# A change to a kernel

A Trainium2 kernel in Tile for eight cores. Each change is traced through the code before it is run; then its result is given, and at the end why.

## The kernel

This version passes the check below.

~~~python
import numpy as np
import concourse.bass as bass
from concourse import mybir
BF = mybir.dt.bfloat16
F32 = mybir.dt.float32
ALU = mybir.AluOpType
ACTF = mybir.ActivationFunctionType
P = 128
GROUPS = [list(range(8))]
NCH = 4
EPS = 1e-5
def input_shard_spec():
    full = ("core_a", "core_b", "hbm")
    return {
        "L0_attn_a_x": (("core_a", "core_b"), None, None),
        "L0_attn_a_W_q": (None, "hbm"),
        "L0_attn_a_W_k": (None, "hbm"),
        "L0_attn_a_W_v": (None, "hbm"),
        "L0_ffn_W_exp": (None, full),
        "L0_ffn_b_exp": (full,),
    }
class K:
    pass
def bc(ap, axis, n):
    a = ap.unsqueeze(axis)
    shape = list(a.shape)
    shape[axis] = n
    return a.to_broadcast(shape)
def kernel(tc, ins, outs):
    nc = tc.nc
    out = outs[0]
    x_d = ins["L0_attn_a_x"]
    import contextlib
    st = contextlib.ExitStack()
    with st:
        const = st.enter_context(tc.sbuf_pool(name="const", bufs=1))
        work = st.enter_context(tc.sbuf_pool(name="work", bufs=2))
        ppool = st.enter_context(tc.sbuf_pool(name="ppool", bufs=12))
        ps_s = st.enter_context(tc.psum_pool(name="ps_s", bufs=2))
        ps_o = st.enter_context(tc.psum_pool(name="ps_o", bufs=2))
        ps_p = st.enter_context(tc.psum_pool(name="ps_p", bufs=2))
        pid = nc.partition_id()
        h = nc.vector.snap(pid % 2)
        bp = nc.vector.snap(pid // 2)
        def pp(shape, dt, name):
            return ps_p.tile(shape, dt, tag="pp", name=name)
        x_sb = const.tile([P, 16, 256], BF, name="x_sb")
        xv = x_d[0].rearrange("(n p) f -> p n f", p=P)
        for c in range(NCH):
            nc.sync.dma_start(out=x_sb[:, 4 * c:4 * c + 4, :], in_=xv[:, 4 * c:4 * c + 4, :])
        wqkv = const.tile([P, 3, 2, 128], BF, name="wqkv")
        for i, n in enumerate(("q", "k", "v")):
            nc.scalar.dma_start(out=wqkv[:, i], in_=ins["L0_attn_a_W_" + n][:, :].rearrange("(f p) c -> p f c", p=P))
        wo = const.tile([P, 2, 256], BF, name="wo")
        nc.scalar.dma_start(out=wo[:], in_=ins["L0_attn_a_W_o"][:, :].rearrange("(f p) c -> p f c", p=P))
        rows = const.tile([1, 3, 256], BF, name="rows")
        nc.gpsimd.dma_start(out=rows[:, 0, :], in_=ins["L0_attn_a_b_o"][:].unsqueeze(0))
        nc.gpsimd.dma_start(out=rows[:, 1, :], in_=ins["L0_ffn_b_con"][:].unsqueeze(0))
        nc.gpsimd.dma_start(out=rows[:, 2, :], in_=ins["L0_ffn_down_bias"][:].unsqueeze(0))
        ones1 = const.tile([1, P], BF, name="ones1")
        nc.vector.memset(ones1[:], 1.0)
        identf = const.tile([P, P], F32, name="identf")
        nc.gpsimd.memset(identf[:], 1.0)
        nc.gpsimd.affine_select(out=identf[:], in_=identf[:], pattern=[[-1, P]], compare_op=ALU.is_equal, fill=0.0, base=0, channel_multiplier=1)
        ident = const.tile([P, P], BF, name="ident")
        nc.vector.tensor_copy(out=ident[:], in_=identf[:])
        pm = const.tile([P, 2], F32, name="pm")
        pmi = const.tile([P, 8, 16], F32, name="pmi")
        nc.vector.tensor_copy(out=pmi[:], in_=identf[:].rearrange("p (a c) -> p a c", c=16))
        for e in range(2):
            nc.vector.tensor_reduce(out=pm[:, e:e + 1], in_=pmi[:].rearrange("p (i e) c -> p e i c", e=2)[:, e], axis=mybir.AxisListType.XY, op=ALU.add)
        nhalf = const.tile([P, 8], F32, name="nhalf")
        nc.vector.memset(nhalf[:], -0.5)
        def ln_stats(src_blocks, tagname):
            n = len(src_blocks)
            st_ = work.tile([P, n, 6], F32, tag=tagname + "st", name=tagname + "st")
            mv = work.tile([P, n, 2], F32, tag=tagname + "mv", name=tagname + "mv")
            for i, s in enumerate(src_blocks):
                nc.vector.bn_stats(out=st_[:, i, :], in_=s)
                nc.vector.bn_aggr(out=mv[:, i, :], in_=st_[:, i, :])
            ve = work.tile([P, n], F32, tag=tagname + "ve", name=tagname + "ve")
            rs = work.tile([P, n], F32, tag=tagname + "rs", name=tagname + "rs")
            nc.gpsimd.tensor_scalar(out=ve[:], in0=mv[:, :, 1], scalar1=EPS, scalar2=None, op0=ALU.add)
            nc.gpsimd.tensor_tensor(out=rs[:], in0=ve[:], in1=nhalf[:, 0:n], op=ALU.pow)
            return mv, rs
        def ln_T(src_blocks, dst, tagname):
            n = len(src_blocks)
            mv, rs = ln_stats(src_blocks, tagname)
            xh = work.tile([P, n, 256], BF, tag=tagname + "xh", name=tagname + "xh")
            for i, s in enumerate(src_blocks):
                nc.vector.tensor_scalar(out=xh[:, i, :], in0=s, scalar1=mv[:, i, 0:1], scalar2=rs[:, i:i + 1], op0=ALU.subtract, op1=ALU.mult)
            t = pp([P, 2, n * P], BF, tagname + "tp")
            for f in range(2):
                for i in range(n):
                    nc.tensor.transpose(t[:, f, i * P:(i + 1) * P], xh[:, i, f * P:(f + 1) * P], ident[:])
            nc.vector.tensor_copy(out=dst, in_=t[:])
        KT = const.tile([P, 2048], BF, name="KT")
        VA = const.tile([P, 16, 8, 17], BF, name="VA")
        nc.gpsimd.memset(VA[:], 1.0)
        LR = const.tile([P, 16, 8], F32, name="LR")
        QT = {}
        def qkv(c):
            xT = work.tile([P, 2, 512], BF, tag="xT1", name="xT1")
            ln_T([x_sb[:, 4 * c + i, :] for i in range(4)], xT[:], "l1")
            kp = pp([P, 512], F32, "kp")
            for f in range(2):
                nc.tensor.matmul(kp[:], lhsT=wqkv[:, 1, f, :], rhs=xT[:, f, :], start=f == 0, stop=f == 1)
            nc.vector.tensor_copy(out=KT[:, 512 * c:512 * c + 512], in_=kp[:])
            qp = pp([P, 512], F32, "qp")
            for f in range(2):
                nc.tensor.matmul(qp[:], lhsT=wqkv[:, 0, f, :], rhs=xT[:, f, :], start=f == 0, stop=f == 1)
            for e in range(2):
                q = work.tile([P, 512], BF, tag="q%d" % e, name="q%d" % e)
                nc.vector.tensor_scalar(out=q[:], in0=qp[:], scalar1=pm[:, e:e + 1], scalar2=None, op0=ALU.mult)
                QT[c, e] = q
            vp = pp([P, 4, P], F32, "vp")
            for i in range(4):
                for f in range(2):
                    nc.tensor.matmul(vp[:, i, :], lhsT=xT[:, f, i * P:(i + 1) * P], rhs=wqkv[:, 2, f, :], start=f == 0, stop=f == 1)
            for i in range(4):
                nc.vector.tensor_copy(out=VA[:, 4 * c + i, :, 0:16], in_=vp[:, i, :].rearrange("p (g d) -> p g d", d=16))
        def attention(c):
            ctx = work.tile([P, 4, P], BF, tag="ctx", name="ctx")
            cv = ctx[:].rearrange("p q (i e d) -> p q e i d", e=2, d=16)
            for e in range(2):
                o = ps_o.tile([P, 4, 4, 17], F32, tag="o", name="o")
                first = True
                nkb = 4 * c + 4
                for kb in range(nkb):
                    j = max(0, kb - 4 * c)
                    n = 512 - 128 * j
                    for ip in range(2):
                        s = ps_s.tile([P, 2, 512], F32, tag="s", name="s")
                        for u in range(2):
                            i = 2 * ip + u
                            nc.tensor.matmul(s[:, u, 0:n], lhsT=KT[32 * i:32 * i + 32, kb * P:(kb + 1) * P],
                                             rhs=QT[c, e][32 * i:32 * i + 32, 128 * j:512], start=True, stop=True)
                        p = ppool.tile([P, 2, 512], BF, tag="p", name="p")
                        nc.scalar.activation(out=p[:, :, 0:n], in_=s[:, :, 0:n], func=ACTF.Exp, scale=0.25)
                        if kb >= 4 * c:
                            nc.gpsimd.affine_select(out=p[:, :, 0:P], in_=p[:, :, 0:P], pattern=[[0, 2], [1, P]],
                                                    compare_op=ALU.is_ge, fill=0.0, base=0, channel_multiplier=-1)
                        for u in range(2):
                            i = 2 * ip + u
                            for qb in range(j, 4):
                                nc.tensor.matmul(o[:, qb, i, :], lhsT=p[:, u, (qb - j) * P:(qb - j + 1) * P], rhs=VA[:, kb, 2 * i + e, :],
                                                 start=first, stop=(kb == 4 * c + qb), skip_group_check=True)
                                first = False
                lr = LR[:, 4 * c:4 * c + 4, :].rearrange("p q (i e) -> p q e i", e=2)[:, :, e]
                nc.vector.reciprocal(out=lr, in_=o[:, :, :, 16])
                for qb in range(4):
                    nc.vector.tensor_tensor(out=cv[:, qb, e], in0=o[:, qb, :, 0:16], in1=bc(lr[:, qb], 2, 16), op=ALU.mult)
            return ctx
        def allgather(dst, src):
            with tc.collective(replica_groups=GROUPS, shared_outs=[dst], sems=1) as cc:
                (recv,) = cc.sems
                inc = cc.remote_dma_broadcast_einops(dst, src, remote_sem=recv, repeat="R p f -> S p R f")
                cc.wait_inc(recv, inc, acquire=[dst])
        W = K()
        def setup_weights():
            wexp = const.tile([P, 2, P], BF, name="wexp")
            nc.sync.dma_start(out=wexp[:], in_=ins["L0_ffn_W_exp"][:, :].rearrange("(f p) c -> p f c", p=P))
            bexp = const.tile([P, 1], BF, name="bexp")
            nc.gpsimd.dma_start(out=bexp[:], in_=ins["L0_ffn_b_exp"][:].unsqueeze(1))
            wcon = const.tile([P, 8, 256], BF, name="wcon")
            nc.sync.dma_start(out=wcon[:], in_=ins["L0_ffn_W_con"][:, :].rearrange("(n p) c -> p n c", p=P))
            upb = const.tile([P, 8], BF, name="upb")
            nc.gpsimd.dma_start(out=upb[:], in_=ins["L0_ffn_up_bias"][:].rearrange("(n p) -> p n", p=P))
            wb = {}
            w3 = {}
            for nm in ("up", "down"):
                wd = ins["L0_ffn_%s_weights" % nm]
                t = const.tile([P, 7, 256], BF, name="wb_" + nm)
                src = wd[0:7, bass.ds(pid * 64, 64), :, :].rearrange("s n o i -> s (n o i)")
                nc.gpsimd.dma_start(out=t[:], in_=src.partition_broadcast(P))
                wb[nm] = t
                t3 = const.tile([P, 3, 4, 4], BF, name="w3_" + nm)
                nc.sync.dma_start(out=t3[:], in_=wd[7:10].rearrange("s (n p) o i -> p s n (o i)", p=P))
                w3[nm] = t3
            def tbuild(nm, eng, down):
                cur = identf
                for i in (reversed(range(7)) if down else range(7)):
                    s = 2 ** i
                    n = 64 // s
                    w = wb[nm][:, i, :].rearrange("p (n s o i) -> p n s o i", n=n, s=s, o=2)
                    nxt = work.tile([P, P], F32, tag="tb" + nm, name="tb" + nm)
                    m0 = work.tile([P, P], F32, tag="tm0" + nm, name="tm0" + nm)
                    m1 = work.tile([P, P], F32, tag="tm1" + nm, name="tm1" + nm)
                    y = cur[:].rearrange("p (n t s) -> p n t s", n=n, t=2)
                    for t in range(2):
                        ov = [m0, m1]
                        for k in range(2):
                            wk = w[:, :, :, k, t] if down else w[:, :, :, t, k]
                            eng.tensor_tensor(out=ov[k][:].rearrange("p (n t s) -> p n t s", n=n, t=2)[:, :, t, :], in0=wk, in1=y[:, :, k, :], op=ALU.mult)
                    eng.tensor_tensor(out=nxt[:], in0=m0[:], in1=m1[:], op=ALU.add)
                    cur = nxt
                r = const.tile([P, P], BF, name="T" + nm)
                eng.tensor_copy(out=r[:], in_=cur[:])
                return r
            Tu = tbuild("up", nc.vector, False)
            Td = tbuild("down", nc.gpsimd, True)
            def mbuild(nm):
                w3v = w3[nm]
                X = const.tile([P, 2, 2, 2, 2, 2], F32, name="X" + nm)
                M = const.tile([P, 2, 2, 2, 2, 4], F32, name="M" + nm)
                w7 = w3v[:, 0].rearrange("p (a2 a1) (o i) -> p a2 a1 o i", a2=2, o=2)
                w8 = w3v[:, 1].rearrange("p (a2 b0) (o i) -> p a2 b0 o i", a2=2, o=2)
                w9 = w3v[:, 2].rearrange("p (b1 b0) (o i) -> p b1 b0 o i", b1=2, o=2)
                for a2 in range(2):
                    for b0 in range(2):
                        for b1 in range(2):
                            nc.gpsimd.tensor_tensor(out=X[:, a2, b0, b1], in0=w7[:, a2, :, b0, :], in1=bc(w8[:, a2, b0, b1, :], 2, 2), op=ALU.mult)
                for b2_ in range(2):
                    for b1 in range(2):
                        for b0 in range(2):
                            nc.gpsimd.tensor_tensor(out=M[:, b2_, b1, b0], in0=X[:, :, b0, b1].rearrange("p a2 a1 a0 -> p a2 (a1 a0)"),
                                                    in1=bc(w9[:, b1, b0, b2_, :], 2, 4), op=ALU.mult)
                return M[:].rearrange("p a b c d e -> p (a b c) (d e)")
            Mu = mbuild("up")
            Md = mbuild("down")
            gmine = const.tile([P, 516], BF, name="gmine")
            nc.vector.memset(gmine[:, 512:516], 0.0)
            wt = pp([P, 256], BF, "wt")
            for f in range(2):
                nc.tensor.transpose(wt[:, f * P:(f + 1) * P], wexp[:, f, :], ident[:])
            wexpT = const.tile([P, 256], BF, name="wexpT")
            nc.vector.tensor_copy(out=wexpT[:], in_=wt[:])
            w1 = pp([P, 257], F32, "w1")
            nc.tensor.matmul(w1[:, 0:256], lhsT=Tu[:], rhs=wexpT[:], start=True, stop=True)
            nc.tensor.matmul(w1[:, 256:257], lhsT=Tu[:], rhs=bexp[:], start=True, stop=True)
            nc.vector.tensor_copy(out=gmine[:, 0:256], in_=w1[:, 0:256])
            nc.vector.tensor_copy(out=gmine[:, 512:513], in_=w1[:, 256:257])
            mdk = const.tile([P, 8], F32, name="mdk")
            nc.gpsimd.tensor_copy(out=mdk[:].unsqueeze(2), in_=Md[:, :, bass.ds(pid, 1)])
            z = const.tile([P, 256], F32, name="z0")
            nc.vector.tensor_scalar(out=z[:], in0=wcon[:, 0, :], scalar1=mdk[:, 0:1], scalar2=None, op0=ALU.mult)
            for b in range(1, 8):
                z2 = const.tile([P, 256], F32 if b < 7 else BF, name="z%d" % b)
                nc.vector.scalar_tensor_tensor(out=z2[:], in0=wcon[:, b, :], scalar=mdk[:, b:b + 1], in1=z[:], op0=ALU.mult, op1=ALU.add)
                z = z2
            wc = pp([P, 256], F32, "wc")
            nc.tensor.matmul(wc[:], lhsT=Td[:], rhs=z[:], start=True, stop=True)
            nc.vector.tensor_copy(out=gmine[:, 256:512], in_=wc[:])
            G = const.tile([P, 8, 516], BF, name="G")
            allgather(G[:], gmine[:])
            W.G = G
            bt = const.tile([P, 8, 8], F32, name="bt")
            nc.vector.tensor_tensor(out=bt[:], in0=Mu, in1=bc(G[:, :, 512], 1, 8), op=ALU.mult)
            bs = const.tile([P, 8], F32, name="bs")
            nc.vector.tensor_reduce(out=bs[:], in_=bt[:], axis=mybir.AxisListType.X, op=ALU.add)
            W.bup = const.tile([P, 8], F32, name="bup")
            nc.vector.tensor_tensor(out=W.bup[:], in0=bs[:], in1=upb[:], op=ALU.add)
            W.up = const.tile([P, 2, 1024], BF, name="Wup")
            for g in range(2):
                D = const.tile([P, 8, 4, P], BF, tag="D", name="D")
                for bi in range(8):
                    for bo in range(4):
                        nc.gpsimd.tensor_scalar(out=D[:, bi, bo, :], in0=ident[:], scalar1=Mu[:, 4 * g + bo, bi:bi + 1], scalar2=None, op0=ALU.mult)
                for f in range(2):
                    wp_ = pp([P, 512], F32, "wpp")
                    for bi in range(8):
                        nc.tensor.matmul(wp_[:], lhsT=G[:, bi, f * P:(f + 1) * P], rhs=D[:, bi], start=bi == 0, stop=bi == 7)
                    nc.vector.tensor_copy(out=W.up[:, f, 512 * g:512 * g + 512], in_=wp_[:])
            W.brow = const.tile([1, 2, 256], BF, name="brow")
            nc.vector.tensor_copy(out=W.brow[:], in_=rows[:, 1:3, :])
        def setup_rwkv():
            raw = const.tile([P, 3, 2, 256], BF, name="raw")
            for i, n in enumerate(("Wr", "Wv", "Wo")):
                nc.sync.dma_start(out=raw[:, i], in_=ins["L0_attn_b_" + n][:, :].rearrange("(f p) c -> p f c", p=P))
            cols = const.tile([P, 3, 2], BF, name="cols")
            for i, n in enumerate(("time_decay", "time_mix_v", "time_mix_r")):
                nc.gpsimd.dma_start(out=cols[:, i], in_=ins["L0_attn_b_" + n][:].rearrange("(f p) -> p f", p=P))
            rT = const.tile([P, 2, 256], BF, name="rT")
            oT = const.tile([P, 2, 256], BF, name="oT")
            for dst, i in ((rT, 0), (oT, 2)):
                t = pp([P, 2, 256], BF, "rwT")
                for f in range(2):
                    for g in range(2):
                        nc.tensor.transpose(t[:, f, g * P:(g + 1) * P], raw[:, i, g, f * P:(f + 1) * P], ident[:])
                nc.vector.tensor_copy(out=dst[:], in_=t[:])
            vo = const.tile([P, 2, 256], F32, name="vo")
            t = pp([P, 2, 256], F32, "vo_ps")
            for f in range(2):
                for m in range(2):
                    nc.tensor.matmul(t[:, f, :], lhsT=raw[:, 1, m, f * P:(f + 1) * P], rhs=oT[:, m, :], start=m == 0, stop=m == 1)
            nc.vector.tensor_copy(out=vo[:], in_=t[:])
            mixf = const.tile([P, 2, 2, 2], F32, name="mixf")
            nc.vector.tensor_copy(out=mixf[:, 0], in_=cols[:, 1:3])
            nc.vector.tensor_scalar(out=mixf[:, 1], in0=cols[:, 1:3], scalar1=-1.0, scalar2=1.0, op0=ALU.mult, op1=ALU.add)
            W.xp = const.tile([P, 2, 2, 512], BF, name="Wxp")
            for a in range(2):
                for f in range(2):
                    nc.vector.tensor_scalar(out=W.xp[:, a, f, 0:256], in0=rT[:, f, :], scalar1=mixf[:, a, 1, f:f + 1], scalar2=None, op0=ALU.mult)
                    nc.vector.tensor_scalar(out=W.xp[:, a, f, 256:512], in0=vo[:, f, :], scalar1=mixf[:, a, 0, f:f + 1], scalar2=0.5, op0=ALU.mult, op1=ALU.mult)
            td = const.tile([P, 2], F32, name="td")
            nc.scalar.activation(out=td[:], in_=cols[:, 0], func=ACTF.Exp)
            dec = const.tile([P, 2], F32, name="dec")
            nc.scalar.activation(out=dec[:], in_=td[:], func=ACTF.Exp, scale=-1.0)
            W.d = const.tile([P, 2, 256], F32, name="dB")
            W.dp = const.tile([P, 2, 257], F32, name="dP")
            zero = const.tile([P, 256], F32, name="zeros")
            nc.vector.memset(zero[:], 0.0)
            nc.vector.memset(W.dp[:, :, 0:1], 1.0)
            for f in range(2):
                nc.vector.tensor_scalar(out=W.d[:, f, :], in0=zero[:], scalar1=dec[:, f:f + 1], scalar2=None, op0=ALU.add)
                nc.vector.tensor_tensor_scan(out=W.dp[:, f, 1:257], data0=W.d[:, f, :], data1=zero[:], initial=1.0, op0=ALU.mult, op1=ALU.add)
            W.S = const.tile([P, 2, 2], F32, name="Sst")
            nc.vector.memset(W.S[:], 0.0)
        def ffn(xin, tag, out_dt):
            xT = work.tile([P, 2, 256], BF, tag="fT", name="fT")
            ln_T([xin[:, t, :] for t in range(2)], xT[:], "l2")
            hpre = work.tile([P, 8, 256], F32, tag="hpre", name="hpre")
            for g in range(4):
                hp = pp([P, 2, 256], F32, "hp")
                for u in range(2):
                    hb = 2 * g + u
                    for f in range(2):
                        nc.tensor.matmul(hp[:, u, :], lhsT=W.up[:, f, hb * P:(hb + 1) * P], rhs=xT[:, f, :], start=f == 0, stop=f == 1)
                nc.vector.tensor_tensor(out=hpre[:, 2 * g:2 * g + 2, :], in0=hp[:], in1=bc(W.bup[:, 2 * g:2 * g + 2], 2, 256), op=ALU.add)
            gT = work.tile([P, 8, 256], BF, tag="gT", name="gT")
            nc.scalar.activation(out=gT[:], in_=hpre[:], func=ACTF.Gelu)
            yp = pp([P, 2, 256], F32, "yp")
            for t in range(2):
                for hb in range(8):
                    nc.tensor.matmul(yp[:, t, :], lhsT=gT[:, hb, t * P:(t + 1) * P], rhs=W.G[:, hb, 256:512], start=hb == 0, stop=False)
                for r in range(2):
                    nc.tensor.matmul(yp[:, t, :], lhsT=ones1[:], rhs=W.brow[:, r, :], start=False, stop=r == 1)
            xo = work.tile([P, 2, 256], out_dt, tag=tag, name=tag)
            nc.vector.tensor_tensor(out=xo[:], in0=yp[:], in1=xin[:], op=ALU.add)
            return xo
        def post(c, ctx):
            call = work.tile([P, 8, 512], BF, tag="big", name="call")
            allgather(call[:], ctx[:].rearrange("p q c -> p (q c)"))
            co = work.tile([P, 1, 2, 1, 256], BF, tag="co", name="co")
            cvw = call[:].rearrange("p (r s) (hh c) -> p r s hh c", s=2, hh=2)
            nc.vector.tensor_copy(out=co[:], in_=cvw[:, bass.ds(bp, 1), :, bass.ds(h, 1), :])
            cT = pp([P, 2, 256], BF, "cT")
            for s in range(2):
                for t in range(2):
                    nc.tensor.transpose(cT[:, s, t * P:(t + 1) * P], co[:, 0, s, 0, t * P:(t + 1) * P], ident[:])
            cTs = work.tile([P, 2, 256], BF, tag="cTs", name="cTs")
            nc.vector.tensor_copy(out=cTs[:], in_=cT[:])
            ap = pp([P, 2, 256], F32, "ap")
            for t in range(2):
                for s in range(2):
                    nc.tensor.matmul(ap[:, t, :], lhsT=cTs[:, s, t * P:(t + 1) * P], rhs=wo[:, s, :], start=s == 0, stop=False)
                nc.tensor.matmul(ap[:, t, :], lhsT=ones1[:], rhs=rows[:, 0, :], start=False, stop=True)
            x1 = work.tile([P, 2, 256], F32, tag="x1", name="x1")
            nc.vector.tensor_tensor(out=x1[:].unsqueeze(1), in0=ap[:].unsqueeze(1), in1=x_sb[:, 4 * c:4 * c + 4, :].rearrange("p (hh t) f -> p hh t f", hh=2)[:, bass.ds(h, 1)], op=ALU.add)
            x2 = ffn(x1, "x2", F32)
            xT = work.tile([P, 2, 256], BF, tag="rT3", name="rT3")
            ln_T([x2[:, t, :] for t in range(2)], xT[:], "l2")
            sc = work.tile([P, 2, 257], F32, tag="sc", name="sc")
            nc.vector.memset(sc[:, :, 0:1], 0.0)
            for f in range(2):
                nc.vector.tensor_tensor_scan(out=sc[:, f, 1:257], data0=W.d[:, f, :], data1=xT[:, f, :], initial=0.0, op0=ALU.mult, op1=ALU.add)
            E = work.tile([P, 2], F32, tag="E", name="E")
            nc.vector.tensor_copy(out=E[:], in_=sc[:, :, 256])
            Ea = work.tile([P, 8, 2], F32, tag="Ea", name="Ea")
            allgather(Ea[:], E[:])
            E2t = work.tile([P, 1, 2, 2], F32, tag="E2", name="E2")
            nc.vector.tensor_copy(out=E2t[:], in_=Ea[:].rearrange("p (r s) f -> p r s f", s=2)[:, bass.ds(bp, 1)])
            E2 = E2t[:, 0]
            tmp = work.tile([P, 2], F32, tag="ctmp", name="ctmp")
            nc.vector.tensor_tensor(out=tmp[:], in0=W.dp[:, :, 256], in1=W.S[:, 0, :], op=ALU.mult)
            nc.vector.tensor_tensor(out=W.S[:, 1, :], in0=tmp[:], in1=E2[:, 0], op=ALU.add)
            car = work.tile([P, 1, 2], F32, tag="car", name="car")
            nc.vector.tensor_copy(out=car[:], in_=W.S[:, bass.ds(h, 1), :])
            tmp2 = work.tile([P, 2], F32, tag="ctmp2", name="ctmp2")
            nc.vector.tensor_tensor(out=tmp2[:], in0=W.dp[:, :, 256], in1=W.S[:, 1, :], op=ALU.mult)
            nc.vector.tensor_tensor(out=W.S[:, 0, :], in0=tmp2[:], in1=E2[:, 1], op=ALU.add)
            pv = work.tile([P, 2, 256], BF, tag="pv", name="pv")
            for f in range(2):
                nc.vector.scalar_tensor_tensor(out=pv[:, f, :], in0=W.dp[:, f, 0:256], scalar=car[:, 0, f:f + 1], in1=sc[:, f, 0:256], op0=ALU.mult, op1=ALU.add)
            x3 = work.tile([P, 2, 256], F32, tag="x3", name="x3")
            for t in range(2):
                rp = pp([P, 512], F32, "rp")
                for f in range(2):
                    nc.tensor.matmul(rp[:], lhsT=xT[:, f, t * P:(t + 1) * P], rhs=W.xp[:, 0, f, :], start=f == 0, stop=False)
                for f in range(2):
                    nc.tensor.matmul(rp[:], lhsT=pv[:, f, t * P:(t + 1) * P], rhs=W.xp[:, 1, f, :], start=False, stop=f == 1)
                th = work.tile([P, 256], F32, tag="th", name="th")
                nc.scalar.activation(out=th[:], in_=rp[:, 0:256], func=ACTF.Tanh, scale=0.5)
                u = work.tile([P, 256], F32, tag="u", name="u")
                nc.vector.scalar_tensor_tensor(out=u[:], in0=th[:], scalar=1.0, in1=rp[:, 256:512], op0=ALU.add, op1=ALU.mult)
                nc.vector.tensor_tensor(out=x3[:, t, :], in0=u[:], in1=x2[:, t, :], op=ALU.add)
            x4 = ffn(x3, "x4", BF)
            ev = work.tile([P, 8, 512], BF, tag="big", name="ev")
            allgather(ev[:], x4[:].rearrange("p t c -> p (t c)"))
            for bb in range(4):
                ov = out[bb, 512 * c:512 * c + 512, :].rearrange("(r t p) f -> p r t f", r=2, t=2)
                for r in range(2):
                    eng = nc.sync
                    eng.dma_start(out=ov[:, r], in_=ev[:, 2 * bb + r, :].rearrange("p (t f) -> p t f", t=2))
        qkv(0)
        ctxs = {0: attention(0)}
        setup_weights()
        setup_rwkv()
        for c in range(1, NCH):
            qkv(c)
            ctxs[c] = attention(c)
            post(c - 1, ctxs[c - 1])
        post(NCH - 1, ctxs[NCH - 1])
~~~

## The check

Each version is built for the chip and then run in the instruction-level simulator with its race detector on. The run must end, and the outputs must be finite and agree with the reference within bounds. A version can fail by a data race, a semaphore race, a deadlock, NaN or inf, wrong values, a read of memory that it has not written, or a refusal by the build. The simulator fills memory that was never written with NaN and refuses most reads of bytes that still belong to an earlier tile. Tile gives a tile its slot at its first write; tiles of one tag take their slots in the order in which the code first writes them, while other ready work may be reordered; a deadlock over slots is found when the kernel is built. The race detector takes semaphore waits and drains, with what follows from them, as order. Queue order serves between TensorE's matmuls and transposes, except in the row-tile case below; on another engine it does not order a compute instruction's write after an earlier compute instruction's read, whatever the distance. It also counts as data races, when nothing orders them, two engines on one PSUM bank and 32-partition quadrant, reads included; two matmuls from different row tiles of one tiling mode into one bank and quadrant; and two Pool instructions in which different Q7 cores both read or both write the same 16 partitions, the cores being counted from each operand's start partition. A wait on an engine's compute instruction covers its earlier compute instructions. Most reads of SBUF or PSUM bytes last written under another tensor's name are refused, padding included.

## Change 1, to the kernel above

~~~diff
--- before.py
+++ after.py
@@ -37,10 +37,11 @@
         work = st.enter_context(tc.sbuf_pool(name="work", bufs=2))
         ppool = st.enter_context(tc.sbuf_pool(name="ppool", bufs=12))
         ps_s = st.enter_context(tc.psum_pool(name="ps_s", bufs=2))
-        ps_o = st.enter_context(tc.psum_pool(name="ps_o", bufs=2))
+        ps_o = st.enter_context(tc.psum_pool(name="ps_o", bufs=1))
         ps_p = st.enter_context(tc.psum_pool(name="ps_p", bufs=2))
         pid = nc.partition_id()
         h = nc.vector.snap(pid % 2)
+        pidv = pid
         bp = nc.vector.snap(pid // 2)
         def pp(shape, dt, name):
             return ps_p.tile(shape, dt, tag="pp", name=name)
@@ -54,9 +55,9 @@
         wo = const.tile([P, 2, 256], BF, name="wo")
         nc.scalar.dma_start(out=wo[:], in_=ins["L0_attn_a_W_o"][:, :].rearrange("(f p) c -> p f c", p=P))
         rows = const.tile([1, 3, 256], BF, name="rows")
-        nc.gpsimd.dma_start(out=rows[:, 0, :], in_=ins["L0_attn_a_b_o"][:].unsqueeze(0))
-        nc.gpsimd.dma_start(out=rows[:, 1, :], in_=ins["L0_ffn_b_con"][:].unsqueeze(0))
-        nc.gpsimd.dma_start(out=rows[:, 2, :], in_=ins["L0_ffn_down_bias"][:].unsqueeze(0))
+        nc.sync.dma_start(out=rows[:, 0, :], in_=ins["L0_attn_a_b_o"][:].unsqueeze(0))
+        nc.sync.dma_start(out=rows[:, 1, :], in_=ins["L0_ffn_b_con"][:].unsqueeze(0))
+        nc.sync.dma_start(out=rows[:, 2, :], in_=ins["L0_ffn_down_bias"][:].unsqueeze(0))
         ones1 = const.tile([1, P], BF, name="ones1")
         nc.vector.memset(ones1[:], 1.0)
         identf = const.tile([P, P], F32, name="identf")
@@ -64,11 +65,9 @@
         nc.gpsimd.affine_select(out=identf[:], in_=identf[:], pattern=[[-1, P]], compare_op=ALU.is_equal, fill=0.0, base=0, channel_multiplier=1)
         ident = const.tile([P, P], BF, name="ident")
         nc.vector.tensor_copy(out=ident[:], in_=identf[:])
-        pm = const.tile([P, 2], F32, name="pm")
-        pmi = const.tile([P, 8, 16], F32, name="pmi")
-        nc.vector.tensor_copy(out=pmi[:], in_=identf[:].rearrange("p (a c) -> p a c", c=16))
-        for e in range(2):
-            nc.vector.tensor_reduce(out=pm[:, e:e + 1], in_=pmi[:].rearrange("p (i e) c -> p e i c", e=2)[:, e], axis=mybir.AxisListType.XY, op=ALU.add)
+        pm = const.tile([P, 4], F32, name="pm")
+        for e in range(4):
+            nc.vector.tensor_reduce(out=pm[:, e:e + 1], in_=identf[:].rearrange("p (g e c) -> p e g c", e=4, c=16)[:, e], axis=mybir.AxisListType.XY, op=ALU.add)
         nhalf = const.tile([P, 8], F32, name="nhalf")
         nc.vector.memset(nhalf[:], -0.5)
         def ln_stats(src_blocks, tagname):
@@ -109,9 +108,11 @@
             qp = pp([P, 512], F32, "qp")
             for f in range(2):
                 nc.tensor.matmul(qp[:], lhsT=wqkv[:, 0, f, :], rhs=xT[:, f, :], start=f == 0, stop=f == 1)
-            for e in range(2):
+            qs = work.tile([P, 512], BF, tag="qs", name="qs")
+            nc.vector.tensor_copy(out=qs[:], in_=qp[:])
+            for e in range(4):
                 q = work.tile([P, 512], BF, tag="q%d" % e, name="q%d" % e)
-                nc.vector.tensor_scalar(out=q[:], in0=qp[:], scalar1=pm[:, e:e + 1], scalar2=None, op0=ALU.mult)
+                nc.vector.tensor_scalar(out=q[:], in0=qs[:], scalar1=pm[:, e:e + 1], scalar2=None, op0=ALU.mult)
                 QT[c, e] = q
             vp = pp([P, 4, P], F32, "vp")
             for i in range(4):
@@ -121,35 +122,36 @@
                 nc.vector.tensor_copy(out=VA[:, 4 * c + i, :, 0:16], in_=vp[:, i, :].rearrange("p (g d) -> p g d", d=16))
         def attention(c):
             ctx = work.tile([P, 4, P], BF, tag="ctx", name="ctx")
-            cv = ctx[:].rearrange("p q (i e d) -> p q e i d", e=2, d=16)
-            for e in range(2):
-                o = ps_o.tile([P, 4, 4, 17], F32, tag="o", name="o")
-                first = True
-                nkb = 4 * c + 4
+            cv = ctx[:].rearrange("p q (g e d) -> p q e g d", e=4, d=16)
+            nkb = 4 * c + 4
+            for e in range(4):
+                o = ps_o.tile([P, 2, 512], F32, tag="o", name="o")
+                ov = o[:, :, 0:136].rearrange("p l (q g d) -> p l q g d", q=4, g=2)
                 for kb in range(nkb):
                     j = max(0, kb - 4 * c)
                     n = 512 - 128 * j
-                    for ip in range(2):
-                        s = ps_s.tile([P, 2, 512], F32, tag="s", name="s")
-                        for u in range(2):
-                            i = 2 * ip + u
-                            nc.tensor.matmul(s[:, u, 0:n], lhsT=KT[32 * i:32 * i + 32, kb * P:(kb + 1) * P],
-                                             rhs=QT[c, e][32 * i:32 * i + 32, 128 * j:512], start=True, stop=True)
-                        p = ppool.tile([P, 2, 512], BF, tag="p", name="p")
-                        nc.scalar.activation(out=p[:, :, 0:n], in_=s[:, :, 0:n], func=ACTF.Exp, scale=0.25)
-                        if kb >= 4 * c:
-                            nc.gpsimd.affine_select(out=p[:, :, 0:P], in_=p[:, :, 0:P], pattern=[[0, 2], [1, P]],
-                                                    compare_op=ALU.is_ge, fill=0.0, base=0, channel_multiplier=-1)
-                        for u in range(2):
-                            i = 2 * ip + u
-                            for qb in range(j, 4):
-                                nc.tensor.matmul(o[:, qb, i, :], lhsT=p[:, u, (qb - j) * P:(qb - j + 1) * P], rhs=VA[:, kb, 2 * i + e, :],
-                                                 start=first, stop=(kb == 4 * c + qb), skip_group_check=True)
-                                first = False
-                lr = LR[:, 4 * c:4 * c + 4, :].rearrange("p q (i e) -> p q e i", e=2)[:, :, e]
-                nc.vector.reciprocal(out=lr, in_=o[:, :, :, 16])
-                for qb in range(4):
-                    nc.vector.tensor_tensor(out=cv[:, qb, e], in0=o[:, qb, :, 0:16], in1=bc(lr[:, qb], 2, 16), op=ALU.mult)
+                    s = ps_s.tile([P, 2, 512], F32, tag="s", name="s")
+                    for g in range(2):
+                        nc.tensor.matmul(s[:, g, 0:n], lhsT=KT[64 * g:64 * g + 64, kb * P:(kb + 1) * P],
+                                         rhs=QT[c, e][64 * g:64 * g + 64, 128 * j:512], start=True, stop=True)
+                    p = ppool.tile([P, 2, 512], BF, tag="p", name="p")
+                    nc.scalar.activation(out=p[:, :, 0:n], in_=s[:, :, 0:n], func=ACTF.Exp, scale=0.25)
+                    if kb >= 4 * c:
+                        nc.gpsimd.affine_select(out=p[:, :, 0:P], in_=p[:, :, 0:P], pattern=[[0, 2], [1, P]],
+                                                compare_op=ALU.is_ge, fill=0.0, base=0, channel_multiplier=-1)
+                    for g in range(2):
+                        for qb in range(j, 4):
+                            for l in range(2):
+                                nc.tensor.matmul(ov[:, l, qb, g, :], lhsT=p[64 * l:64 * l + 64, g, (qb - j) * P:(qb - j + 1) * P],
+                                                 rhs=VA[64 * l:64 * l + 64, kb, 4 * g + e, :],
+                                                 start=(kb == 0 and g == 0 and qb == 0), stop=(kb == 4 * c + qb), skip_group_check=True)
+                oh = work.tile([P, 136], F32, tag="oh", name="oh")
+                nc.vector.tensor_copy(out=oh[:], in_=o[:, 1, 0:136])
+                os_ = work.tile([P, 4, 2, 17], F32, tag="os", name="os")
+                nc.vector.tensor_tensor(out=os_[:].rearrange("p q g d -> p (q g d)"), in0=o[:, 0, 0:136], in1=oh[:], op=ALU.add)
+                lr = LR[:, 4 * c:4 * c + 4, :].rearrange("p q (g e) -> p q e g", e=4)[:, :, e]
+                nc.vector.reciprocal(out=lr, in_=os_[:, :, :, 16])
+                nc.vector.tensor_tensor(out=cv[:, :, e], in0=os_[:, :, :, 0:16], in1=bc(lr, 3, 16), op=ALU.mult)
             return ctx
         def allgather(dst, src):
             with tc.collective(replica_groups=GROUPS, shared_outs=[dst], sems=1) as cc:
@@ -161,18 +163,18 @@
             wexp = const.tile([P, 2, P], BF, name="wexp")
             nc.sync.dma_start(out=wexp[:], in_=ins["L0_ffn_W_exp"][:, :].rearrange("(f p) c -> p f c", p=P))
             bexp = const.tile([P, 1], BF, name="bexp")
-            nc.gpsimd.dma_start(out=bexp[:], in_=ins["L0_ffn_b_exp"][:].unsqueeze(1))
+            nc.sync.dma_start(out=bexp[:], in_=ins["L0_ffn_b_exp"][:].unsqueeze(1))
             wcon = const.tile([P, 8, 256], BF, name="wcon")
             nc.sync.dma_start(out=wcon[:], in_=ins["L0_ffn_W_con"][:, :].rearrange("(n p) c -> p n c", p=P))
             upb = const.tile([P, 8], BF, name="upb")
-            nc.gpsimd.dma_start(out=upb[:], in_=ins["L0_ffn_up_bias"][:].rearrange("(n p) -> p n", p=P))
+            nc.sync.dma_start(out=upb[:], in_=ins["L0_ffn_up_bias"][:].rearrange("(n p) -> p n", p=P))
             wb = {}
             w3 = {}
             for nm in ("up", "down"):
                 wd = ins["L0_ffn_%s_weights" % nm]
                 t = const.tile([P, 7, 256], BF, name="wb_" + nm)
                 src = wd[0:7, bass.ds(pid * 64, 64), :, :].rearrange("s n o i -> s (n o i)")
-                nc.gpsimd.dma_start(out=t[:], in_=src.partition_broadcast(P))
+                nc.sync.dma_start(out=t[:], in_=src.partition_broadcast(P))
                 wb[nm] = t
                 t3 = const.tile([P, 3, 4, 4], BF, name="w3_" + nm)
                 nc.sync.dma_start(out=t3[:], in_=wd[7:10].rearrange("s (n p) o i -> p s n (o i)", p=P))
@@ -197,6 +199,9 @@
                 r = const.tile([P, P], BF, name="T" + nm)
                 eng.tensor_copy(out=r[:], in_=cur[:])
                 return r
+            def hilo(dst, o, src):
+                nc.vector.tensor_copy(out=dst[:, o:o + 1], in_=src)
+                nc.vector.tensor_tensor(out=dst[:, o + 1:o + 2], in0=src, in1=dst[:, o:o + 1], op=ALU.subtract)
             Tu = tbuild("up", nc.vector, False)
             Td = tbuild("down", nc.gpsimd, True)
             def mbuild(nm):
@@ -218,8 +223,7 @@
                 return M[:].rearrange("p a b c d e -> p (a b c) (d e)")
             Mu = mbuild("up")
             Md = mbuild("down")
-            gmine = const.tile([P, 516], BF, name="gmine")
-            nc.vector.memset(gmine[:, 512:516], 0.0)
+            g1m = const.tile([P, 258], BF, name="g1m")
             wt = pp([P, 256], BF, "wt")
             for f in range(2):
                 nc.tensor.transpose(wt[:, f * P:(f + 1) * P], wexp[:, f, :], ident[:])
@@ -228,39 +232,48 @@
             w1 = pp([P, 257], F32, "w1")
             nc.tensor.matmul(w1[:, 0:256], lhsT=Tu[:], rhs=wexpT[:], start=True, stop=True)
             nc.tensor.matmul(w1[:, 256:257], lhsT=Tu[:], rhs=bexp[:], start=True, stop=True)
-            nc.vector.tensor_copy(out=gmine[:, 0:256], in_=w1[:, 0:256])
-            nc.vector.tensor_copy(out=gmine[:, 512:513], in_=w1[:, 256:257])
+            nc.vector.tensor_copy(out=g1m[:, 0:256], in_=w1[:, 0:256])
+            hilo(g1m, 256, w1[:, 256:257])
+            G1 = const.tile([P, 8, 258], BF, name="G1")
+            allgather(G1[:], g1m[:])
             mdk = const.tile([P, 8], F32, name="mdk")
-            nc.gpsimd.tensor_copy(out=mdk[:].unsqueeze(2), in_=Md[:, :, bass.ds(pid, 1)])
+            nc.vector.tensor_copy(out=mdk[:].unsqueeze(2), in_=Md[:, :, bass.ds(pidv, 1)])
+            muk = const.tile([P, 1, 8], F32, name="muk")
+            nc.vector.tensor_copy(out=muk[:], in_=Mu[:, bass.ds(pidv, 1), :])
+            ubk = const.tile([P, 1], F32, name="ubk")
+            nc.vector.tensor_copy(out=ubk[:], in_=upb[:, bass.ds(pidv, 1)])
             z = const.tile([P, 256], F32, name="z0")
             nc.vector.tensor_scalar(out=z[:], in0=wcon[:, 0, :], scalar1=mdk[:, 0:1], scalar2=None, op0=ALU.mult)
             for b in range(1, 8):
-                z2 = const.tile([P, 256], F32 if b < 7 else BF, name="z%d" % b)
+                z2 = const.tile([P, 256], F32 if b < 7 else BF, tag="z%d" % (b % 2 if b < 7 else 7), name="z%d" % b)
                 nc.vector.scalar_tensor_tensor(out=z2[:], in0=wcon[:, b, :], scalar=mdk[:, b:b + 1], in1=z[:], op0=ALU.mult, op1=ALU.add)
                 z = z2
+            g2m = const.tile([P, 514], BF, name="g2m")
             wc = pp([P, 256], F32, "wc")
             nc.tensor.matmul(wc[:], lhsT=Td[:], rhs=z[:], start=True, stop=True)
-            nc.vector.tensor_copy(out=gmine[:, 256:512], in_=wc[:])
-            G = const.tile([P, 8, 516], BF, name="G")
-            allgather(G[:], gmine[:])
-            W.G = G
-            bt = const.tile([P, 8, 8], F32, name="bt")
-            nc.vector.tensor_tensor(out=bt[:], in0=Mu, in1=bc(G[:, :, 512], 1, 8), op=ALU.mult)
-            bs = const.tile([P, 8], F32, name="bs")
+            nc.vector.tensor_copy(out=g2m[:, 256:512], in_=wc[:])
+            D = const.tile([P, 8, P], BF, name="D")
+            for bi in range(8):
+                nc.gpsimd.tensor_scalar(out=D[:, bi, :], in0=ident[:], scalar1=muk[:, 0, bi:bi + 1], scalar2=None, op0=ALU.mult)
+            wp_ = pp([P, 2, P], F32, "wpp")
+            for f in range(2):
+                for bi in range(8):
+                    nc.tensor.matmul(wp_[:, f, :], lhsT=G1[:, bi, f * P:(f + 1) * P], rhs=D[:, bi, :], start=bi == 0, stop=bi == 7)
+            nc.vector.tensor_copy(out=g2m[:, 0:256], in_=wp_[:].rearrange("p f c -> p (f c)"))
+            b1 = const.tile([P, 8], F32, name="b1")
+            nc.vector.tensor_tensor(out=b1[:], in0=G1[:, :, 256], in1=G1[:, :, 257], op=ALU.add)
+            bt = const.tile([P, 8], F32, name="bt")
+            nc.vector.tensor_tensor(out=bt[:], in0=muk[:, 0, :], in1=b1[:], op=ALU.mult)
+            bs = const.tile([P, 1], F32, name="bs")
             nc.vector.tensor_reduce(out=bs[:], in_=bt[:], axis=mybir.AxisListType.X, op=ALU.add)
+            bk = const.tile([P, 1], F32, name="bk")
+            nc.vector.tensor_tensor(out=bk[:], in0=bs[:], in1=ubk[:], op=ALU.add)
+            hilo(g2m, 512, bk[:])
+            G2 = const.tile([P, 8, 514], BF, name="G2")
+            allgather(G2[:], g2m[:])
+            W.G = G2
             W.bup = const.tile([P, 8], F32, name="bup")
-            nc.vector.tensor_tensor(out=W.bup[:], in0=bs[:], in1=upb[:], op=ALU.add)
-            W.up = const.tile([P, 2, 1024], BF, name="Wup")
-            for g in range(2):
-                D = const.tile([P, 8, 4, P], BF, tag="D", name="D")
-                for bi in range(8):
-                    for bo in range(4):
-                        nc.gpsimd.tensor_scalar(out=D[:, bi, bo, :], in0=ident[:], scalar1=Mu[:, 4 * g + bo, bi:bi + 1], scalar2=None, op0=ALU.mult)
-                for f in range(2):
-                    wp_ = pp([P, 512], F32, "wpp")
-                    for bi in range(8):
-                        nc.tensor.matmul(wp_[:], lhsT=G[:, bi, f * P:(f + 1) * P], rhs=D[:, bi], start=bi == 0, stop=bi == 7)
-                    nc.vector.tensor_copy(out=W.up[:, f, 512 * g:512 * g + 512], in_=wp_[:])
+            nc.vector.tensor_tensor(out=W.bup[:], in0=G2[:, :, 512], in1=G2[:, :, 513], op=ALU.add)
             W.brow = const.tile([1, 2, 256], BF, name="brow")
             nc.vector.tensor_copy(out=W.brow[:], in_=rows[:, 1:3, :])
         def setup_rwkv():
@@ -269,7 +282,7 @@
                 nc.sync.dma_start(out=raw[:, i], in_=ins["L0_attn_b_" + n][:, :].rearrange("(f p) c -> p f c", p=P))
             cols = const.tile([P, 3, 2], BF, name="cols")
             for i, n in enumerate(("time_decay", "time_mix_v", "time_mix_r")):
-                nc.gpsimd.dma_start(out=cols[:, i], in_=ins["L0_attn_b_" + n][:].rearrange("(f p) -> p f", p=P))
+                nc.sync.dma_start(out=cols[:, i], in_=ins["L0_attn_b_" + n][:].rearrange("(f p) -> p f", p=P))
             rT = const.tile([P, 2, 256], BF, name="rT")
             oT = const.tile([P, 2, 256], BF, name="oT")
             for dst, i in ((rT, 0), (oT, 2)):
@@ -315,7 +328,7 @@
                 for u in range(2):
                     hb = 2 * g + u
                     for f in range(2):
-                        nc.tensor.matmul(hp[:, u, :], lhsT=W.up[:, f, hb * P:(hb + 1) * P], rhs=xT[:, f, :], start=f == 0, stop=f == 1)
+                        nc.tensor.matmul(hp[:, u, :], lhsT=W.G[:, hb, f * P:(f + 1) * P], rhs=xT[:, f, :], start=f == 0, stop=f == 1)
                 nc.vector.tensor_tensor(out=hpre[:, 2 * g:2 * g + 2, :], in0=hp[:], in1=bc(W.bup[:, 2 * g:2 * g + 2], 2, 256), op=ALU.add)
             gT = work.tile([P, 8, 256], BF, tag="gT", name="gT")
             nc.scalar.activation(out=gT[:], in_=hpre[:], func=ACTF.Gelu)
~~~

### Trace

1. Hunks in order.
 - `ps_o` goes from `bufs=2` to `bufs=1`; `pidv = pid` is added.
 - The `rows` loads move from the Pool queue to SP.
 - `pm` becomes [P,4], built straight from `identf`; `pmi` is gone.
 - `qkv` adds `qs`, and masked queries `q0`..`q3`.
 - `attention` loops over four `e`, with 64-row matmuls. `o` is [P,2,512] F32, and `oh`/`os_` combine its halves.
 - More loads move to SP (`bexp`, `upb`, `wb_*`, and later `cols`).
 - `hilo` is added. `gmine`/`G` is split into `g1m`/`G1` and `g2m`/`G2`, with two allgathers. `mdk`, `muk` and `ubk` are taken at `pidv` on Vector. The `z` tiles get tags, `D` shrinks and `Wup` is removed.
 - `ffn` reads `W.G[:, hb, f*P:...]` in place of `W.up`.

2. PSUM space. `s` is 2*512*4 = 4096 bytes, two banks, times 2 bufs = 4. `o` is also 4096 bytes, two banks, times 1 = 2. `pp` is at most one bank ([P,2,512] BF is 2048 bytes), times 2 = 2. The total is 8 of 8 banks, which fits exactly.

3. Head mapping. Partition p of `identf` has its 1 in column p; the view `"p (g e c) -> p e g c"` at `e` sums to 1 when (p//16)%4 == e. Head 4g+e covers partitions 64g+16e to 64g+16e+15, inside `KT[64 * g:64 * g + 64]`. The other 48 rows meet zeros of `q`. Rounding to BF in `qs` before a 0/1 mask gives the same bytes as masking first. `VA[..., 4 * g + e, :]` picks the same head, because VA's head index is column//16. The mapping is right.

4. Row tiles: can two 64-row matmuls hit one bank? For `s`, g=0 uses rows 0-63 into bank 0 of the slot, and g=1 uses rows 64-127 into bank 1. For `o`, `l` selects both `p[64 * l:64 * l + 64]` and `ov[:, l]`, hence bank l. Slot reuse keeps the same row half on the same bank. The index `g` inside `o` moves columns only and does not change the row tile. The Trainium skill warns that different row tiles may not access one bank at once; here each bank has one row tile. This closes at `ov[:, l, qb, g, :]`.

5. Accumulation flags. The skill's PSUM page says the first-matmul flag clears the written bits of the whole 2 KiB bank on the quadrants written. `start=(kb == 0 and g == 0 and qb == 0)` is true once for l=0 and once for l=1, each the first write to its bank for that `e`.
 - c=0, kb=0: j=0, so qb=0 occurs. The next write (qb=0, g=0, l=1) starts bank 1. Later ones find clear bits at fresh columns and overwrite, then add at later kb.
 - c=0, kb=2: j=2, n=256, qb=2,3 use `p` columns 0:128 and 128:256, which were written.
 - c=3, kb=15: j=3, only qb=3 receives, n=128.
 All eight (qb,g) regions are written by kb=0 because j=0 there for every c. Nothing stale is added.

6. Does the diagonal `p` mask still hold? Columns 0:P are query block qb=j, which is the diagonal block; `base=0, channel_multiplier=-1` keeps column >= key. The two middle entries are the two `g` heads. Right.

7. Combining. `oh` copies bank 1, columns 0:136; 4*2*17 = 136. The add takes `o[:, 0, 0:136]` from PSUM and `oh` from SBUF, so only one PSUM input, which the skill's limit allows. `os_[:, :, :, 16]` is [P,4,2] and `lr` is [P,4,2]. The multiply has [P,4,2,16] everywhere. Steps q,g are 34,17 for `os_`, 8,4 for `lr`, and 128,64 for `cv`, so the first two dims even merge. Over e=0..3, all 128 columns of `ctx` are filled. Correct.

8. One `o` buffer: can it deadlock? The e+1 first write waits for the two Vector reads of the old `o`. Those reads wait only for matmuls already earlier in the TensorE stream. Scores for e+1 use `s` and `p`, whose readers precede as well. There is no cycle, and the Vector reads do not overlap a new write since the slot is released after them.

9. Register use. `pid` was used on Pool and, through `nc.vector.snap(pid % 2)`, evaluated on Vector, so `bass.ds(pidv, 1)` on Vector has a basis. `bass.ds(pid * 64, 64)` on SP is new. `pid` comes from `nc.partition_id()` without an engine; no printed line limits it to one engine, and its definition is not shown.

10. Moved DMAs. The skill's DMA page ties casting and accumulation to Pool; a move to SP is legal only if no dtype changes. `wb_*` reads the same DRAM tensor as `w3_*`, which SP already loaded into BF, so it is BF. For the vectors (`b_o`, `b_con`, `b_exp`, biases, `time_*`) the DRAM dtype is not printed. All weights and x go through SP or ACT into BF tiles without a cast, which makes BF vectors likely. Element-wise runs such as `(n p) -> p n` make 1024 two-byte descriptors, far below 65,535 per engine. This remains a residual risk only.

11. First gather. `g1m[:, 0:256]` and column 256 come from `w1`; column 257 is `src` minus its rounded value, with one PSUM and one SBUF input. All 258 columns are written before `allgather(G1[:], g1m[:])`. The former zero padding is gone; nothing reads it.

12. Block algebra. Formerly W.up[m, f, hb*128+n] = sum over bi of `G[n,bi,fP+m]` * Mu[n,hb,bi]. Now core pid computes only hb=pid with `muk = Mu[:, pid, :]`: `wp_[m,f,n]` sums `G1[n,bi,fP+m]` * muk[n,bi]. It goes to `g2m[:, 0:256]` as f*128+n, and after the gather `W.G[:, hb, f * P:(f + 1) * P]` has contraction m on partitions and n on columns. This matches. Columns 256:512 hold `wc` as before. The bias is the sum of muk times (hi+lo) plus `upb[:, pid]`, sent as hi and lo, and restored by `G2[:, :, 512]` + `G2[:, :, 513]`.

13. `wp_` in one bank (1024 bytes): f=1's start clears bits after f=0's group has finished, so no sum is lost. `g2m` is fully written: 0:256, 256:512, 512, 513. `G2` has 514 columns, all received.

14. The `z` tags with `bufs=1`. b=1 writes tag z1 reading z0; b=2 writes tag z0 reading z1, when the old z0's last reader (b=1) is past; b=3 writes z1 reading z2, and so on; b=7 uses tag z7. Each new tile never shares the slot of its own input. If the first tile's default tag is `z` rather than `z0`, it merely has its own slot. Each in turn is written whole before being read, and the true dependence chain orders reuse.

15. Collectives. Both new calls use the same `allgather` helper, in the same order on every core, and G2's inputs need G1's wait only. `G1` and `G2` are separate const tiles, so neither overwrites the other.

16. SBUF. Added: `q2`,`q3` 4096, `qs` 2048, `oh`+`os` about 2200, G1 about 4100 bytes. Removed: Wup 4096, D 6144, `z` at least 4096, pmi 512. The growth is nearly zero or negative, so the sum is skipped.

17. Weighing. No fault is certain. The riskiest new accesses are the 64-row matmuls into `o`, closed by `ov[:, l, qb, g, :]` matching the bank to the row tile, with one start per bank. What is left is the unprinted dtype of the vectors now loaded by SP, and `pid` on SP, either of which would be a build refusal. The forecast is a pass.

Verdict before the run: it passes the check (chance of passing: 82 in 100).

### Result

The version passed the check.

## Why change 1 passed

A near version produced NaN or inf:

~~~text
concourse.bass_interp.WorkerFailure: Worker process crashed during simulation: 6 (exit code 1), 8 (exit code 1)
Worker 6 raised bass_rust.NonfiniteError: g1m_665 has 1 nan elements, 0.0030281007751937986%
(The other workers' errors are in this exception's `raised`, and on stderr.)
~~~

From that version to this one:

~~~diff
--- before.py
+++ after.py
@@ -200,4 +200,7 @@
                 eng.tensor_copy(out=r[:], in_=cur[:])
                 return r
+            def hilo(dst, o, src):
+                nc.vector.tensor_copy(out=dst[:, o:o + 1], in_=src)
+                nc.vector.tensor_tensor(out=dst[:, o + 1:o + 2], in0=src, in1=dst[:, o:o + 1], op=ALU.subtract)
             Tu = tbuild("up", nc.vector, False)
             Td = tbuild("down", nc.gpsimd, True)
@@ -231,5 +234,5 @@
             nc.tensor.matmul(w1[:, 256:257], lhsT=Tu[:], rhs=bexp[:], start=True, stop=True)
             nc.vector.tensor_copy(out=g1m[:, 0:256], in_=w1[:, 0:256])
-            nc.vector.tensor_copy(out=g1m[:, 256:258].bitcast(F32), in_=w1[:, 256:257])
+            hilo(g1m, 256, w1[:, 256:257])
             G1 = const.tile([P, 8, 258], BF, name="G1")
             allgather(G1[:], g1m[:])
@@ -258,13 +261,18 @@
                     nc.tensor.matmul(wp_[:, f, :], lhsT=G1[:, bi, f * P:(f + 1) * P], rhs=D[:, bi, :], start=bi == 0, stop=bi == 7)
             nc.vector.tensor_copy(out=g2m[:, 0:256], in_=wp_[:].rearrange("p f c -> p (f c)"))
+            b1 = const.tile([P, 8], F32, name="b1")
+            nc.vector.tensor_tensor(out=b1[:], in0=G1[:, :, 256], in1=G1[:, :, 257], op=ALU.add)
             bt = const.tile([P, 8], F32, name="bt")
-            nc.vector.tensor_tensor(out=bt[:], in0=muk[:, 0, :], in1=G1[:, :, 256:258].bitcast(F32)[:, :, 0], op=ALU.mult)
+            nc.vector.tensor_tensor(out=bt[:], in0=muk[:, 0, :], in1=b1[:], op=ALU.mult)
             bs = const.tile([P, 1], F32, name="bs")
             nc.vector.tensor_reduce(out=bs[:], in_=bt[:], axis=mybir.AxisListType.X, op=ALU.add)
-            nc.vector.tensor_tensor(out=g2m[:, 512:514].bitcast(F32), in0=bs[:], in1=ubk[:], op=ALU.add)
+            bk = const.tile([P, 1], F32, name="bk")
+            nc.vector.tensor_tensor(out=bk[:], in0=bs[:], in1=ubk[:], op=ALU.add)
+            hilo(g2m, 512, bk[:])
             G2 = const.tile([P, 8, 514], BF, name="G2")
             allgather(G2[:], g2m[:])
             W.G = G2
-            W.bup = G2[:, :, 512:514].bitcast(F32)[:, :, 0]
+            W.bup = const.tile([P, 8], F32, name="bup")
+            nc.vector.tensor_tensor(out=W.bup[:], in0=G2[:, :, 512], in1=G2[:, :, 513], op=ALU.add)
             W.brow = const.tile([1, 2, 256], BF, name="brow")
             nc.vector.tensor_copy(out=W.brow[:], in_=rows[:, 1:3, :])
~~~

The change could most easily have broken where a bias kept to more than BF16 precision rides in a BF16 gather buffer. The near version wrote it as raw F32 bits: `g1m[:, 256:258].bitcast(F32)`. An F32 word split into two BF16 elements leaves a low half made of arbitrary mantissa bits. Where its eight exponent-position bits are all ones and its low bits are not all zero, that half reads as a BF16 NaN.

The message fits: `g1m_665 has 1 nan elements, 0.0030281007751937986%`. `g1m` is 128*258 = 33024 elements, and 1/33024 is that percentage. The message does not print the element's index; a low half in column 256 (little-endian) is the likely one. Two workers crashed, and worker 6's error is the one printed.

In the passing version `hilo(g1m, 256, w1[:, 256:257])` stores two real BF16 numbers, the rounded value and the remainder. `b1` adds them again in F32, and `hilo(g2m, 512, bk[:])` does the same for the second gather. The deciding rule, that `g1m`, which `allgather(G1[:], g1m[:])` sends as BF16, is tested for nonfinite values as BF16, rests on the message, whose percentage counts the BF16 elements of `g1m`.

The other large risk, the 64-row matmuls, holds because `s[:, g, 0:n]` and `ov[:, l, qb, g, :]` give each row half its own bank.

On a chip. No chip run of this version is shown, and a pass in the simulator leaves that open.

The trace in hindsight. Steps 4, 5, 11 and 12 carry the pass: one row tile per bank, one start per bank, and a high and low pair rejoined after each gather. Step 11 lists the bias columns but not why two numbers replace one F32 word, which is what the near run shows.

Step 14 holds whichever default tag the first tile has, since the input of each new `z` tile always carries another tag.

Steps 9 and 10 rested on unprinted facts, the engines holding `pid` and the vectors' DRAM dtype; the build's acceptance settles both for this check.

To carry over. When a change packs a wider float into a narrower gather buffer that is sent in its own dtype, check whether every element is finite in that dtype; a high and low pair of real numbers is, while a bitcast word need not be.
